# A change to a kernel

A Trainium2 kernel in raw Bass. Each change is traced through the code before it is run; then its result is given, and at the end why.

## The inputs

From the reference program:

~~~python
kernel_name = 'mk_conv_attn_hybrid_d2_conv_nchw256_r4_55dfe7'
~~~

The reference program's inputs, by name, type and shape:

~~~text
x: float32 [32, 64, 56, 56]
L0_conv_weight: float32 [64, 64, 3, 3]
L1_attn_W_q: float32 [64, 32]
L1_attn_W_k: float32 [64, 32]
L1_attn_W_v: float32 [64, 32]
L1_attn_W_o: float32 [32, 64]
L1_attn_b_o: float32 [64]
L1_ffn_Wr: float32 [64, 8]
L1_ffn_br: float32 [8]
L1_ffn_W1: float32 [8, 64, 64]
L1_ffn_b1: float32 [8, 64]
L1_ffn_g1: float32 [8, 64]
L1_ffn_be1: float32 [8, 64]
L1_ffn_m1: float32 [8, 64]
L1_ffn_v1: float32 [8, 64]
L1_ffn_W2: float32 [8, 64, 64]
L1_ffn_b2: float32 [8, 64]
L1_ffn_g2: float32 [8, 64]
L1_ffn_be2: float32 [8, 64]
L1_ffn_m2: float32 [8, 64]
L1_ffn_v2: float32 [8, 64]
L1_ffn_Wo: float32 [8, 64, 64]
L1_ffn_bo: float32 [8, 64]
~~~

## The kernel

This version passes the check below. Parts that the changes do not touch are left out, as marked.

~~~python
import numpy as np
import concourse.bass as bass
from concourse import mybir
from contextlib import ExitStack
F32, F32R = mybir.dt.float32, mybir.dt.float32r
ALU, ACT, AX = mybir.AluOpType, mybir.ActivationFunctionType, mybir.AxisListType
P = 128
C = 64
HW = 56
PAIRS = HW // 2
HALF = PAIRS * HW
S = 2 * HALF
U = 32
HID, EXP = 64, 8
EP = EXP // 2
CH = 4
CW = HALF // CH
CP = PAIRS // CH
QC = 8
QW = HALF // QC
KB = -(-S // P)
# ... lines 22 to 27 stand in the diff
AHEAD = 5
PADW = HW + 2
RB = -(-HALF // P)
RW = RB * P
SCALE = 1.0 / float(np.sqrt(U))
N_M0 = 4 * CH + AHEAD * MR * MC + AHEAD
# ... lines 34 to 53 stand in the diff
        if kind == "var":
            order.append((at + 5 + lag, "norms", "hi", (q,)))
        at += 2.5
    order += [(STATS_AT + 2.5 * m, "normalize", "stats", (m,)) for m in range(MC)]
    at = STATS_AT + 2.5 * MC
    order += [(at + 1, "normalize", "moments", ()), (at + 5 + lag, "normalize", "pair", ()), (at + 8 + lag, "normalize", "shift", ())]
    order += [(at + 12 + 4 * r + lag, "normalize", "pad", (r,)) for r in range(CH)]
    at = CONV_AT
    for kind, q in (("conv", 0), ("mean", 0), ("conv", 1), ("var", 0), ("mean", 1), ("conv", 2), ("var", 1), ("mean", 2),
                    ("conv", 3), ("var", 2), ("mean", 3), ("var", 3)):
        order.append((at + lag, "prepare", kind, (q,)))
        if kind == "var":
            order += [(at + 7 + 2 * n, "prepare", "proj", (q, n)) for n in range(4)]
        at += 3
    order += [(at + 5 + 3 * n + lag, "prepare", "values", (n,)) for n in range(2)]
    border = at + 12
    ahead = AHEAD * MR
    for b in range(KB):
        start, blocks, places, stage = (border, ahead, SLOT - 6 - border, "prepare") if b < ahead else (0.5, KB - ahead, border - 6, "attend")
        for m in range(MC):
            place = start + (b % ahead * MC + m) * places / (blocks * MC)
            order.append((place, stage, "max", (b, m)))
        if b % MR == MR - 1 or b == KB - 1:
            order.append((place + 1.3, stage, "blockmax", (b // MR,)))
            order.append((place + 2.6, stage, "negate", (b // MR,)))
            order.append((place + 4.2, stage, "row", (b // MR,)))
    return sorted(order, key=lambda entry: entry[0])
def rows_needed(c):
    return -(-(c + 1) * 2 * QW // (P * MR))
class Place:
    def __init__(self, slot, use, after):
        self.slot, self.use, self.after = slot, use, after
# ... lines 86 to 92 left out
    def count(self, per, n):
        return self.c * per + n if self.t is None else self.t * (2 * per) + (self.c * per + n)
    def number(self):
        return self.c if self.t is None else self.t * 2 + self.c
def wait(engine, semaphore, value):
    if not isinstance(value, int) or value > 0:
        engine.wait_ge(semaphore, value)
def wait_apart(engine, semaphore, value, passed):
    wait(engine, semaphore, value)
    engine.sem_inc(passed, 1)
def walk(engine, images, lag, step):
    order = timeline(lag)
    def slot(normalize, prepare, attend, norms):
        stages = {"normalize": normalize, "prepare": prepare, "attend": attend, "norms": norms}
        uses, after = {}, {}
        for _, stage, kind, args in order:
            if stages[stage] is not None:
                if kind in ("proj", "max", "row"):
                    uses[kind, args] = len(uses)
                elif kind == "blockmax":
                    after[kind, args] = uses["max", (min(args[0] * MR + MR, KB) - 1, MC - 1)] + 1
                elif kind == "score" and args[1] == 0:
                    needed = rows_needed(args[0]) - 1
                    after[kind, args] = 0 if needed < AHEAD else uses["row", (needed,)] + 1
        at = attend if attend is not None else norms
        for _, stage, kind, args in order:
            if stages[stage] is not None:
                place = Place(None if attend is None and norms is None else at, uses.get((kind, args)), after.get((kind, args)))
                step(stage, kind, stages[stage], place, *args)
# ... lines 122 to 132 left out
def attention_phase(nc, images, x, conv_w, w_q, w_k, w_v, w_o, b_o, ident_in, block_in, pair_in, t2_dram, hi_dram, lo_dram, ident, feat):
# ... lines 134 to 136 left out
    with ctx:
        def sb(name, shape, dt=F32):
            return ctx.enter_context(nc.sbuf_tensor(name, shape, dt))
        def sem(name):
            return ctx.enter_context(nc.semaphore(name))
# ... lines 142 to 148 left out
        wq_st, wk_st = sb("wq_st", [P, 4, U]), sb("wk_st", [P, 4, U])
        wv_st = sb("wv_st", [P, U])
        wo_st, den_st = sb("wo_st", [P, C]), sb("den_st", [P, C])
        bo_col = sb("bo_col", [P, 1])
        xin = sb("xin", [P, S])
        xpk = sb("xpk", [P, HALF])
        pad = sb("pad", [P, HW + 2, PADW], F32R)
        stats, mv, mv2 = sb("stats", [P, MC, 6]), sb("mv", [P, 2]), sb("mv2", [P, 2])
        gm, gsq, gvar, gln, gs, gb = (sb(n, [P, 2]) for n in ("gm", "gsq", "gvar", "gln", "gs", "gb"))
        tres, xn = sb("tres", [P, HALF]), sb("xn", [P, HALF])
        sq, rstd = sb("sq", [P, 2, CW]), sb("rstd", [P, 2, CW])
# ... lines 160 to 169 stand in the diff
        xn2 = sb("xn2", [P, HALF])
        sq2, rstd2 = sb("sq2", [P, 2, CW]), sb("rstd2", [P, 2, CW])
        hi, lo = sb("hi", [P, HALF], F32R), sb("lo", [P, HALF], F32R)
        pb = [ctx.enter_context(nc.psum_tensor(f"bank{j}", [P, 512], F32)) for j in range(8)]
        s_bank, o_bank, m_bank, x0, x1 = pb[0:3], pb[3], pb[4:6], pb[6], pb[7]
        conv_loaded, loaded_w, weights_ready, setup = sem("conv_loaded"), sem("loaded_w"), sem("weights_ready"), sem("setup")
        signs_ready, conv_turned, fills_done = sem("signs_ready"), sem("conv_turned"), sem("fills_done")
        x_loaded, xpk_loaded = sem("x_loaded"), sem("xpk_loaded")
        dve_chain, pool_chain, dve_passed, pool_passed = sem("dve_chain"), sem("pool_chain"), sem("dve_passed"), sem("pool_passed")
        moments_ready, pair_done, gvar_ready, gln_ready, gs_ready, gb_ready = (
            sem(n) for n in ("moments_ready", "pair_done", "gvar_ready", "gln_ready", "gs_ready", "gb_ready"))
        pad_hi, pad_lo = sem("pad_hi"), sem("pad_lo")
        conv_done, tres_ready, mean_done, cent_ready, sq_ready, var_done, rln_ready, rstd_ready, xn_ready, base_ready = (
            sem(n) for n in ("conv_done", "tres_ready", "mean_done", "cent_ready", "sq_ready", "var_done", "rln_ready", "rstd_ready", "xn_ready", "base_ready"))
        m_done, part_hi, m_used = sem("m_done"), sem("part_hi"), sem("m_used")
        v_done, v_ready = sem("v_done"), sem("v_ready")
        negmax_ready, row_done, row_ready = sem("negmax_ready"), sem("row_done"), sem("row_ready")
# ... lines 187 to 192 stand in the diff
                return tile[part, 0:S].rearrange("p (c a i) -> p c a i", a=2, i=QW)[:, q * CW // QW:(q + 1) * CW // QW, n, :]
            return tile[part, (n - 2) * HALF + q * CW:(n - 2) * HALF + (q + 1) * CW]
        def piece(tile, q):
            return tile[:, q * CW:(q + 1) * CW]
        with nc.Block() as block1:
            @block1.sync
            def _(sp):
                def load(dst, src):
                    sp.dma_start(dst, src).then_inc(loaded_w, 16)
                sp.dma_start(conv_raw[:], conv_w.rearrange("o i a b -> o i (a b)")).then_inc(conv_loaded, 16)
                load(ident[:], ident_in)
                load(block[:], block_in)
                load(pair[:], pair_in)
                for h in range(2):
                    rows = slice(h * C, (h + 1) * C)
                    for r in range(4):
                        load(wq_st[rows, r, :], w_q)
                        load(wk_st[rows, r, :], w_k)
# ... lines 211 to 218 stand in the diff
                        sp.wait_ge(pad_hi, image.count(CH, 0))
                        sp.wait_ge(pad_lo, image.count(CH, 0))
                        sp.wait_ge(tres_ready, image.count(CH, 0))
                    src = x_flat[bass.ds(n, 1)].rearrange("i c n -> (i c) n")
                    for h in range(2):
                        sp.dma_start(xin[h * C:(h + 1) * C, :], src).then_inc(x_loaded, 16)
                    for h in range(2):
                        sp.dma_start(xpk[h * C:(h + 1) * C, :].rearrange("c (r w) -> c r w", w=HW),
                                     x_rows[bass.ds(n, 1), h].rearrange("i c r w -> (i c) r w")).then_inc(xpk_loaded, 16)
                def store(image):
                    n, par = image.number(), image.parity
                    def to(dram):
                        return dram[bass.ds(n, 1)].rearrange("i a c n -> (i a c) n")
                    sp.wait_ge(t2_ready, image.count(4 * QC, 4 * QC))
                    sp.dma_start(to(t2_dram), t2[:, par, :]).then_inc(t2_stored, 16)
                    sp.wait_ge(hi_ready, image.count(CH, CH))
                    sp.dma_start(to(hi_dram), hi[:].bitcast(F32)).then_inc(hi_stored, 16)
                    sp.wait_ge(lo_ready, image.count(CH, CH))
                    sp.dma_start(to(lo_dram), lo[:].bitcast(F32)).then_inc(lo_stored, 16)
# ... lines 238 to 254 left out
            def _(gp):
                gp.memset(wo_st[:], 0.0).then_inc(fills_done, 1)
                gp.memset(den_st[:], 0.0)
                gp.memset(pad[:].bitcast(F32), 0.0)
                gp.memset(conv_st[:].bitcast(F32), 0.0)
                gp.memset(eps5[:], 1e-5)
                gp.memset(neg_max[:].bitcast(F32), 0.0)
                gp.memset(feat[:], 0.0)
                gp.memset(probs[:], 0.0)
# ... lines 264 to 276 stand in the diff
                        wait_apart(gp, pad_hi, im.count(CH, r + 1), pool_passed)
                        gp.tensor_scalar(xin[:, cols], xin[:, cols], gs[:, 0:1], gb[:, 0:1], ALU.mult, ALU.add).then_inc(pool_chain, 1)
                        gp.wait_ge(pool_chain, im.count(CH, 1 + r))
                        inner = pad[C:P, 1 + rows.start:1 + rows.stop, 1:1 + HW]
                        gp.tensor_tensor(inner, xin[C:P, cols].rearrange("c (h w) -> c h w", w=HW), inner.bitcast(F32), ALU.subtract).then_inc(pad_lo, 1)
                        gp.wait_ge(pad_lo, im.count(CH, r + 1))
                    elif (stage, kind) == ("prepare", "var"):
                        q, = a
                        gp.wait_ge(rstd_ready, im.count(CH, q + 1))
                        gp.tensor_tensor(piece(xn, q), piece(xn, q), rstd[:, q % 2, :], ALU.mult).then_inc(xn_ready, 1)
                        gp.wait_ge(xn_ready, im.count(CH, q + 1))
                        gp.tensor_tensor(piece(base[:, im.parity, :], q), piece(tres, q), piece(xn, q), ALU.add).then_inc(base_ready, 1)
                    elif (stage, kind) == ("norms", "var"):
                        q, = a
                        gp.wait_ge(rstd2_ready, im.count(CH, q + 1))
                        gp.tensor_tensor(piece(xn2, q), piece(xn2, q), rstd2[:, q % 2, :], ALU.mult).then_inc(xn2_ready, 1)
                        gp.wait_ge(xn2_ready, im.count(CH, q + 1))
                        gp.tensor_tensor(piece(feat, q), piece(feat, q), piece(xn2, q), ALU.add).then_inc(feat_ready, 1)
                        gp.wait_ge(hi_ready, im.count(CH, q + 1))
                        if q == 0:
                            wait(gp, lo_stored, im.count(16, 0))
                        gp.tensor_tensor(piece(lo, q), piece(xn2, q), piece(hi, q).bitcast(F32), ALU.subtract).then_inc(lo_ready, 1)
                walk(gp, images, 2.2, step)
            @block1.vector
# ... lines 301 to 311 stand in the diff
                v.tensor_scalar(conv_neg[:], conv_raw[:], 0.0, None, ALU.is_lt).then_inc(dve_chain, 1)
                v.tensor_scalar(conv_raw[:], conv_raw[:], 0.0, None, ALU.is_gt).then_inc(dve_chain, 1)
                dve.wait_ge(dve_chain, 2)
# ... lines 315 to 321 stand in the diff
                    dve.wait_ge(conv_turned, tap + 1)
                    v.tensor_copy(conv_st[:, dy, dx, 0:C], m_bank[tap % 2][:, 0:C])
                    v.tensor_copy(conv_st[:, dy + 1, dx, C:P], m_bank[tap % 2][:, 0:C]).then_inc(weights_ready, 1)
                def step(stage, kind, im, place, *a):
                    par = im.parity
                    if kind == "max":
                        b, m = a
                        dve.wait_ge(m_done, place.m(place.use + 1))
                        v.tensor_reduce(part_max[:, b, m:m + 1], m_bank[place.bank()][:, 0:MW], AX.X, ALU.max).then_inc(m_used, 1)
                    elif kind == "blockmax":
                        r, = a
                        blocks = slice(r * MR, min((r + 1) * MR, KB))
                        dve.wait_ge(m_used, place.m(place.after))
                        v.tensor_reduce(block_max[:, blocks], part_max[:, blocks, :], AX.X, ALU.max).then_inc(negmax_ready, 1)
                    elif kind == "negate":
                        r, = a
                        blocks = slice(r * MR, min((r + 1) * MR, KB))
                        dve.wait_ge(negmax_ready, im.count(2 * NMR, 2 * r + 1))
                        v.tensor_scalar(neg_max[:, KS + blocks.start:KS + blocks.stop], block_max[:, blocks], -1.0, None, ALU.mult).then_inc(negmax_ready, 1)
                    elif kind == "row":
                        r, = a
                        n0, n1 = r * MR * P, min((r + 1) * MR * P, S)
                        dve.wait_ge(m_done, place.m(place.use + 1))
                        v.tensor_copy(qs[par][KS:KS + 1, n0:n1], m_bank[place.bank()][KS:KS + 1, 0:n1 - n0]).then_inc(m_used, 1)
                    elif stage == "normalize":
# ... lines 347 to 351 left out
                        elif kind == "moments":
# ... lines 353 to 356 left out
                            v.scalar_tensor_tensor(mv2[:, 1:2], mv[:, 0:1], mv[:, 0:1], mv[:, 1:2], ALU.mult, ALU.add).then_inc(moments_ready, 1)
                        elif kind == "pair":
                            dve.wait_ge(pair_done, im.count(1, 1))
                            v.tensor_copy(gm[:], x0[:, 0:2]).then_inc(dve_chain, 1)
# ... lines 361 to 364 left out
                        elif kind == "shift":
# ... lines 366 to 369 left out
                    elif stage == "prepare":
                        if kind == "conv":
# ... lines 372 to 375 left out
                            v.tensor_tensor(piece(tres, q), x0[:, 0:CW], piece(xpk, q), ALU.add).then_inc(tres_ready, 1)
                        elif kind == "mean":
                            q, = a
                            dve.wait_ge(mean_done, im.count(CH, q + 1))
                            v.tensor_tensor(piece(xn, q), piece(tres, q), x0[:, 0:CW], ALU.subtract).then_inc(cent_ready, 1)
                        elif kind == "proj":
                            q, n = a
                            which = (qs, ks)[n // 2][par]
                            part = slice(U, 2 * U) if n < 2 else slice(2 * U, 3 * U)
                            dst, src = proj_cols(which, part, q, n), m_bank[place.bank()][part, 0:CW]
                            if n < 2:
                                src = src.rearrange("p (c i) -> p c i", i=QW)
                            dve.wait_ge(part_hi, im.count(4 * CH, 4 * q + n + 1))
                            v.tensor_tensor(dst, src, dst.bitcast(F32), ALU.subtract).then_inc(m_used, 1)
                    elif kind == "project":
                        c, = a
                        dve.wait_ge(proj_done, im.count(QC, c + 1))
                        if c == 0 and im.c:
                            wait(dve, t2_stored, im.count(16, -16))
                    elif kind == "divide":
                        c, n = a
                        cols = slice(c * QW, (c + 1) * QW)
                        if n < 2:
                            half = slice(n * QW // 2, (n + 1) * QW // 2)
                            v.reciprocal(rden[:, half], x1[:, QW + half.start:QW + half.stop]).then_inc(t2_ready, 1)
                            return
                        dve.wait_ge(t2_ready, im.count(4 * QC, 4 * c + n))
                        if n == 2:
                            v.tensor_tensor(onorm[:], x1[:, 0:QW], rden[:], ALU.mult).then_inc(t2_ready, 1)
                        else:
                            v.scalar_tensor_tensor(t2[:, par, cols], onorm[:], bo_col[:, 0:1], base[:, par, cols], ALU.add, ALU.add).then_inc(t2_ready, 1)
                    elif stage == "norms" and kind == "mean":
                        q, = a
                        if q == 0:
                            wait(dve, lo_ready, im.count(CH, 0))
                        dve.wait_ge(mean2_done, im.count(CH, q + 1))
                        v.tensor_tensor(piece(xn2, q), piece(t2[:, par, :], q), x1[:, 0:CW], ALU.subtract).then_inc(cent2_ready, 1)
                walk(dve, images, DVE_LAG, step)
            @block1.scalar
            def _(act):
# ... lines 416 to 418 left out
                def step(stage, kind, im, place, *a):
                    par = im.parity
                    if stage == "normalize":
                        if kind == "pair":
# ... lines 423 to 425 left out
                            s.activation(gs[:, 0:1], gln[:, 0:1], ACT.Exp, scale=-0.5).then_inc(gs_ready, 1)
                        elif kind == "pad":
                            r, = a
                            if r == 0:
                                act.wait_ge(gb_ready, im.count(1, 1))
                                wait(act, conv_done, im.count(CH, 0))
                            rows = slice(1 + r * HW // CH, 1 + (r + 1) * HW // CH)
                            cols = slice(r * S // CH, (r + 1) * S // CH)
                            s.activation(pad[:, rows, 1:1 + HW], xin[:, cols].rearrange("c (h w) -> c h w", w=HW), ACT.Identity,
                                         bias=gb[:, 0:1], scale=gs[:, 0:1]).then_inc(pad_hi, 1)
                    elif stage == "prepare":
                        if kind == "mean":
# ... lines 438 to 440 left out
                        elif kind == "var":
                            q, = a
                            act.wait_ge(var_done, im.count(CH, q + 1))
                            s.activation(rstd[:, q % 2, :], x0[:, 0:CW], ACT.Ln, bias=eps5[:]).then_inc(rln_ready, 1)
                            act.wait_ge(rln_ready, im.count(CH, q + 1))
                            s.activation(rstd[:, q % 2, :], rstd[:, q % 2, :], ACT.Exp, scale=-0.5).then_inc(rstd_ready, 1)
                        elif kind == "proj":
                            q, n = a
                            src = m_bank[place.bank()][0:KS, 0:CW]
                            if n < 2:
                                src = src.rearrange("p (c i) -> p c i", i=QW)
                            act.wait_ge(m_done, place.m(place.use + 1))
                            s.activation(proj_cols((qs, ks)[n // 2][par], slice(0, KS), q, n), src, ACT.Copy).then_inc(part_hi, 1)
                        elif kind == "values":
# ... lines 455 to 474 stand in the diff
                            s.activation(sq2[:, q % 2, :], piece(xn2, q), ACT.Square).then_inc(sq2_ready, 1)
                        elif kind == "var":
                            act.wait_ge(var2_done, im.count(CH, q + 1))
                            s.activation(rstd2[:, q % 2, :], x1[:, 0:CW], ACT.Ln, bias=eps5[:]).then_inc(rln2_ready, 1)
                            act.wait_ge(rln2_ready, im.count(CH, q + 1))
                            s.activation(rstd2[:, q % 2, :], rstd2[:, q % 2, :], ACT.Exp, scale=-0.5).then_inc(rstd2_ready, 1)
                        elif kind == "hi":
                            act.wait_ge(xn2_ready, im.count(CH, q + 1))
                            if q == 0:
                                wait(act, hi_stored, im.count(16, 0))
                            s.activation(piece(hi, q), piece(xn2, q), ACT.Copy).then_inc(hi_ready, 1)
                walk(act, images, 2.2, step)
# ... lines 487 to 493 stand in the diff
                        pe.wait_ge(weights_ready, tap - 1)
                    mm(m_bank[tap % 2][:, 0:C], conv_sign[:, tap, :, :].rearrange("o h i -> o (h i)"), ident[0:C, 0:C], start=True, stop=True).then_inc(conv_turned, 1)
                pe.wait_ge(weights_ready, 9)
                pe.wait_ge(setup, 1)
                def step(stage, kind, im, place, *a):
                    par = im.parity
                    if kind == "max":
# ... lines 501 to 503 left out
                        wait(pe, m_used, place.m(place.use - 1))
                        mm(m_bank[place.bank()][:, 0:MW], qs[par][0:KS, b * P:(b + 1) * P], ks[par][0:KS, m * MW:(m + 1) * MW], start=True, stop=True).then_inc(m_done, 1)
                    elif kind == "row":
                        r, = a
                        pe.wait_ge(negmax_ready, im.count(2 * NMR, 2 * r + 2))
                        wait(pe, m_used, place.m(place.use - 1))
                        for b in range(r * MR, min((r + 1) * MR, KB)):
                            last = mm(m_bank[place.bank()][0:KS + 1, b % MR * P:(b % MR + 1) * P], neg_max[:, b:b + KS + 1], ident_r[:], start=True, stop=True)
# ... lines 512 to 536 stand in the diff
                        if c == 0:
                            wait(pe, rln2_ready, im.count(CH, 0))
                        else:
                            pe.wait_ge(t2_ready, im.count(4 * QC, 4 * c - 1))
                        for n, weights in enumerate((wo_st, den_st)):
# ... lines 542 to 548 stand in the diff
                                pe.wait_ge(t2_ready, im.count(4 * QC, 4 * QC))
                            elif q == 1:
                                pe.wait_ge(cent2_ready, im.count(CH, 1))
                            else:
                                pe.wait_ge(rln2_ready, im.count(CH, q - 1))
                            mm(x1[:, 0:CW], block[:], piece(t2[:, par, :], q), start=True, stop=True).then_inc(mean2_done, 1)
                        elif kind == "var":
                            if q < 3:
# ... lines 557 to 560 left out
                            mm(x1[:, 0:CW], block[:], sq2[:, q % 2, :], start=True, stop=True).then_inc(var2_done, 1)
                    elif kind == "pair":
                        pe.wait_ge(moments_ready, im.count(1, 1))
                        wait(pe, v_ready, im.count(2, 0))
                        mm(x0[:, 0:2], pair[:], mv2[:], start=True, stop=True).then_inc(pair_done, 1)
                    elif kind == "conv":
# ... lines 567 to 572 left out
                        for r in range(4):
                            for dx in range(3):
                                top = 2 * CP * q + r
                                last = mm(x0[:, 0:CW].rearrange("p (r w) -> p r w", w=HW), conv_st[:, r, dx, :],
                                          pad[:, top:top + 2 * CP - 1:2, dx:dx + HW], start=r + dx == 0, stop=r + dx == 5)
                        last.then_inc(conv_done, 1)
                    elif kind == "mean":
# ... lines 580 to 583 left out
                        mm(x0[:, 0:CW], block[:], piece(tres, q), start=True, stop=True).then_inc(mean_done, 1)
                    elif kind == "var":
# ... lines 586 to 591 left out
                        mm(x0[:, 0:CW], block[:], sq[:, q % 2, :], start=True, stop=True).then_inc(var_done, 1)
                    elif kind == "proj":
# ... lines 594 to 596 left out
                        wait(pe, m_used, place.m(place.use - 1))
                        h, weights = n % 2, (wq_st, wk_st)[n // 2]
                        rows = slice(h * C, (h + 1) * C)
                        mm(m_bank[place.bank()][:, 0:CW], weights[rows].rearrange("p r u -> p (r u)"), xn[rows, q * CW:(q + 1) * CW], start=True, stop=True).then_inc(m_done, 1)
                    elif kind == "values":
# ... lines 602 to 607 left out
                        b0, b1 = (0, 13) if n == 0 else (13, KB)
                        for b in range(b0, b1):
                            at, end = b * P, min((b + 1) * P, S)
                            while at < end:
                                h, row = at // HALF, at % P
                                stop = min(end, (h + 1) * HALF, at + (P if row == 0 else 64 if row == 64 else 32))
                                last = mm(x0[row:row + stop - at, (b - b0) * U:(b - b0 + 1) * U], xn[h * C:(h + 1) * C, at - h * HALF:stop - h * HALF],
                                          wv_st[h * C:(h + 1) * C, :], start=True, stop=True)
                                at = stop
                        last.then_inc(v_done, 1)
# ... lines 618 to 620 left out
def expert_phase(nc, images, w_r, b_r, w1, b1, g1, be1, m1, v1, w2, b2, g2, be2, m2, v2, w3, b3, select_in,
# ... lines 622 to 625 left out
    with ctx:
        def sb(name, shape, dt=F32):
            return ctx.enter_context(nc.sbuf_tensor(name, shape, dt))
        def sem(name):
            return ctx.enter_context(nc.semaphore(name))
# ... lines 631 to 637 left out
        cols = {n: sb("col_" + n, [P, EP]) for n in ("b1", "g1", "be1", "m1", "v1", "b2", "g2", "be2", "m2", "v2")}
# ... lines 639 to 642 left out
        NB = 2 * RB
        logits, shifted, powers, gates = (sb(n, [P, NB, EXP]) for n in ("logits", "shifted", "powers", "gates"))
        top, total, inverse = sb("top", [P, NB]), sb("total", [P, NB]), sb("inverse", [P, NB])
# ... lines 646 to 652 left out
        pb = [ctx.enter_context(nc.psum_tensor(f"ebank{j}", [P, 2, 512], F32)) for j in range(4)]
        bank1, bank2, bank3, bank4 = pb
        loaded, filled, cols_ready, row_ready, chain, w_ready = (sem(n) for n in ("loaded2", "filled2", "cols_ready", "rows_ready2", "chain2", "w_ready2"))
        c2_ready, b3_done, logits_done, shift_ready, powers_ready, gates_ready, turned, turn_saved = (
            sem(n) for n in ("c2_ready", "b3_done", "logits_done", "shift_ready", "powers_ready", "gates_ready", "turned", "turn_saved"))
        half_done = sem("half_done")
        gate_done, gate_saved, gate_passed = sem("gate_done"), sem("gate_saved"), sem("gate_passed")
        xs_loaded, res_loaded, res_ready = sem("xs_loaded"), sem("res_loaded"), sem("res_ready")
        a_done, a_half, h1_ready, b_done, h2_ready, c_done, fin_ready, stored = (
            sem(n) for n in ("a_done", "a_half", "h1_ready", "b_done", "h2_ready", "c_done", "fin_ready", "out_stored"))
        TURN_BANKS = -(-NB // 4)
        with nc.Block() as block2:
            @block2.sync
            def _(sp):
                def load(dst, src):
                    sp.dma_start(dst, src).then_inc(loaded, 16)
                load(select[:], select_in)
                for h in range(2):
                    load(w1f[h * C:(h + 1) * C, :].rearrange("d (e h) -> d e h", h=HID), w1.rearrange("e d h -> d e h"))
                    load(wr_sb[h * C:(h + 1) * C, :], w_r)
                    load(w3f[h * C:(h + 1) * C, :, :], rows_of(w3)[h])
                    for name, src in (("b1", b1), ("g1", g1), ("be1", be1), ("m1", m1), ("v1", v1), ("b2", b2), ("g2", g2), ("be2", be2), ("m2", m2), ("v2", v2)):
                        sp.dma_start(cols[name][h * C:(h + 1) * C, :], src.rearrange("(e a) h -> a h e", a=2)[h], allow_slow_non_contiguous=True).then_inc(loaded, 16)
                load(b3f[:], b3)
                load(br_row[:], b_r.partition_broadcast(P))
                load(g2row[:], g2.rearrange("e k -> (e k)").partition_broadcast(P))
                load(v2row[:], v2.rearrange("e k -> (e k)").partition_broadcast(P))
                sp.wait_ge(filled, 1)
                for h in range(2):
                    load(w2f[h * C:(h + 1) * C, :, h * HID:(h + 1) * HID], rows_of(w2)[h])
# ... lines 683 to 689 left out
            def _(act):
# ... lines 691 to 698 left out
                s.activation(tmp["r1"][:], tmp["l1"][:], ACT.Exp, scale=-0.5)
                s.activation(tmp["r2"][:], tmp["l2"][:], ACT.Exp, scale=-0.5)
                s.activation(s2row[:], r2row[:], ACT.Exp, scale=-0.5).then_inc(row_ready, 1)
                act.wait_ge(shift_ready, 1)
                s.activation(powers[:], shifted[:], ACT.Exp).then_inc(powers_ready, 1)
            @block2.vector
            def _(dve):
# ... lines 706 to 716 left out
                for n in "12":
# ... lines 718 to 720 left out
                    link(v.tensor_tensor(tmp["c" + n][:], tmp["p" + n][:], cols["be" + n][:], ALU.add))
# ... lines 722 to 724 left out
                for e in range(EXP):
                    rows = slice((e % 2) * HID, (e % 2 + 1) * HID)
                    last = v.tensor_copy(c2_st[rows, e // 2, e:e + 1], tmp["c2"][rows, e // 2:e // 2 + 1])
                last.then_inc(c2_ready, 1)
                dve.wait_ge(b3_done, 1)
                v.tensor_tensor(b3w[:, 0, :], bank4[0:EXP, 0, 0:C], b3f[:], ALU.add)
                v.tensor_tensor(b3w[:, 1, :], bank4[0:EXP, 0, 0:C], b3f[:], ALU.add)
                dve.wait_ge(logits_done, 1)
                link(v.scalar_tensor_tensor(logits[:], bank4[:, 1, 0:NB * EXP].rearrange("p (b e) -> p b e", e=EXP), 1.0 / images,
                                            br_row[:].rearrange("p (b e) -> p b e", b=1).broadcast_to([P, NB, EXP]), ALU.mult, ALU.add))
# ... lines 735 to 737 left out
                link(v.tensor_reduce(total[:], powers[:], AX.X, ALU.add))
                link(v.reciprocal(inverse[:], total[:]))
# ... lines 740 to 745 left out
            def _(pe):
                mm = nc.tensor.matmul
                pe.wait_ge(c2_ready, 1)
                for e in range(EP):
                    last = mm(bank4[0:EXP, 0, 0:C], c2_st[:, e, :], w3f[:, e, :], start=e == 0, stop=e == EP - 1)
                last.then_inc(b3_done, 1)
                for b in range(NB):
                    if b == RB:
                        last.then_inc(half_done, 1)
                        pe.wait_ge(half_done, 1)
                    rows = slice(b // RB * C, (b // RB + 1) * C)
                    at = b % RB * P
                    last = mm(bank4[:, 1, b * EXP:(b + 1) * EXP], feat[rows, at:at + P], wr_sb[rows, :], start=True, stop=True)
                last.then_inc(logits_done, 1)
                pe.wait_ge(gates_ready, 1)
                for n in range(TURN_BANKS):
                    if n >= 2:
                        pe.wait_ge(turn_saved, n - 1)
                    for b in range(4 * n, min(4 * n + 4, NB)):
                        last = mm(bank3[0:EXP, n % 2, b % 4 * P:(b % 4 + 1) * P], gates[:, b, :], ident[:], start=True, stop=True)
                    last.then_inc(turned, 1)
        class Turn:
            def __init__(self, half, r, g=0):
                self.half, self.r, self.g = half, r, g
            def count(self, per, n):
                return self.half * (CH * groups * per) + self.r * (groups * per) + self.g * per + n
            def block_count(self, per, n):
                return self.half * (CH * per) + self.r * per + n
        def turns(engine, prologue, body):
            with engine.Fori(0, 2) as half:
                with engine.Fori(0, CH) as r:
                    if prologue is not None:
                        prologue(Turn(half, r))
                    with engine.Fori(0, groups) as g:
                        body(Turn(half, r, g))
        def part(dram, turn, j):
            return dram[bass.ds(turn.g * 4 + j, 1), bass.ds(turn.half, 1), :, bass.ds(turn.r * CW, CW)].rearrange("i a c n -> (i a c) n")
        with nc.Block() as block3:
# ... lines 784 to 796 left out
            def _(gp):
                def body(turn):
                    for p in range(2):
# ... lines 800 to 802 left out
                        gp.tensor_tensor(res[:, p, :], res[:, p, :], bias_w[:], ALU.add).then_inc(res_ready, 1)
                    for p in range(2):
                        gp.wait_ge(fin_ready, turn.count(2, p + 1))
                        for h in range(2):
                            dst = out_rows[bass.ds(turn.g * 4 + 2 * p + h, 1), bass.ds(turn.half, 1), :, bass.ds(turn.r * CP, CP), :]
# ... lines 808 to 811 left out
            def _(act):
                s = nc.scalar
                def prologue(turn):
                    act.wait_ge(fin_ready, turn.block_count(2 * groups, 0))
                    act.wait_ge(res_ready, turn.block_count(2 * groups, 0))
                    for e in range(EP + 1):
                        act.wait_ge(gate_done, turn.block_count(EP + 1, e + 1))
                        s.activation(gate_w[:, e, :] if e < EP else bias_w[:], bank4[:, e % 2, 0:CW], ACT.Copy).then_inc(gate_saved, 1)
                def body(turn):
                    for n in range(2 * EP):
                        act.wait_ge(a_half, turn.count(2 * EP, n + 1))
                        e = n % EP
                        s.activation(h1[:, n % 2, :, :], bank1[:, :, 0:CW], ACT.Relu, bias=tmp["c1"][:, e:e + 1], scale=tmp["s1"][:, e:e + 1]).then_inc(h1_ready, 1)
                turns(act, prologue, body)
            @block3.vector
            def _(dve):
# ... lines 828 to 838 left out
                def finish(turn, p):
# ... lines 840 to 843 left out
                    v.tensor_tensor(fin[:, p, :], bank3[:, p, 0:CW], res[:, p, :], ALU.add).then_inc(fin_ready, 1)
                turns(dve, None, body)
            @block3.tensor
            def _(pe):
                mm = nc.tensor.matmul
                def prologue(turn):
                    for e in range(EP + 1):
                        wait_apart(pe, gate_saved, turn.block_count(EP + 1, max(e - 1, 0)), gate_passed)
                        weights = select[:, e, :] if e < EP else b3w[:].rearrange("e a c -> e (a c)")
                        mm(bank4[:, e % 2, 0:CW], weights, gates_t[:, bass.ds(turn.half * RW + turn.r * CW, CW)], start=True, stop=True).then_inc(gate_done, 1)
                def body(turn):
                    for n in range(2 * EP + 2):
                        if n < 2 * EP:
# ... lines 857 to 860 left out
                            for j in range(2):
                                mm(bank1[:, j, 0:CW], w1h[:, e * P:(e + 1) * P], xs[:, 2 * p + j, :], start=True, stop=False)
                                last = mm(bank1[:, j, 0:CW], w1l[:, e * P:(e + 1) * P], xs[:, 2 * p + j, :], start=False, stop=True)
                            last.then_inc(a_half, 1)
# ... lines 865 to 867 left out
                        if 1 <= n <= 2 * EP:
# ... lines 869 to 871 left out
                            for j in range(2):
                                last = mm(bank2[:, j, 0:CW], w2f[:, m % EP, :], h1[:, m % 2, j, :], start=True, stop=True)
                            last.then_inc(b_done, 1)
                        if n >= 2:
# ... lines 876 to 880 left out
                            for j in range(2):
                                last = mm(bank3[j * C:(j + 1) * C, p, 0:CW], w3f[:, e, :], h2[:, m % 2, j, :], start=e == 0, stop=e == EP - 1)
                            if e == EP - 1:
                                last.then_inc(c_done, 1)
                turns(pe, prologue, body)
def build(nc, images, x, conv_w, w_q, w_k, w_v, w_o, b_o, w_r, b_r, w1, b1, g1, be1, m1, v1,
# ... lines 887 to 890 left out
    with nc.sbuf_tensor("ident", [P, P], F32) as ident, nc.sbuf_tensor("feat", [P, RW], F32) as feat:
        attention_phase(nc, images, x, conv_w, w_q, w_k, w_v, w_o, b_o, ident_in, block_in, pair_in, t2_dram, hi_dram, lo_dram, ident, feat)
        expert_phase(nc, images, w_r, b_r, w1, b1, g1, be1, m1, v1, w2, b2, g2, be2, m2, v2, w3, b3, select_in,
# ... lines 894 to 905 left out
def kernel(**inputs):
# ... lines 907 to 910 left out
    for name, a in [(n, inputs[n]) for n in INPUTS] + list(constants().items()):
        a = np.ascontiguousarray(a)
        arrays[f"in_{name}_dram"] = a
        args.append(nc.dram_tensor(f"in_{name}_dram", a.shape, F32, kind="ExternalInput").ap())
# ... lines 915 to 919 left out
~~~

## The check

Each version is built for the chip and then run in the instruction-level simulator with its race detector on. The run must end, and the outputs must be finite and agree with the reference within bounds. A version can fail by a data race, a semaphore race, a deadlock, NaN or inf, wrong values, a read of memory that it has not written, or a refusal by the build. The simulator fills memory that was never written with NaN and refuses most reads of bytes that still belong to an earlier tile.

## Change 1, to the kernel above

~~~diff
--- before.py
+++ after.py
@@ -22,6 +22,9 @@
 SP = KB * P
 MC = 7
 MW = S // MC
+VT = 3
+GROUPS = KB // VT
+NP = 8
 KS = 3 * U
 MR = 4
 NMR = -(-KB // MR)
@@ -34,20 +37,24 @@
 N_M = 4 * CH + KB * MC + NMR
 STEPS = KB + 1
 SLOT = QC * STEPS
+SUM_AFTER, VALUE_AFTER = 1.2, 4.3
 DVE_LAG = 0.0
 CONV_AT, NORMS_AT, STATS_AT = 3, 10, 85
 def timeline(lag):
     order = []
     for c in range(QC):
-        for k in range(0, KB, 2):
-            order.append((c * STEPS + k, "attend", "score", (c, k)))
-            if k + 1 < KB:
-                order.append((c * STEPS + k + 1, "attend", "score", (c, k + 1)))
-            order.append((c * STEPS + k + 3.1, "attend", "value", (c, k)))
-        end, stage = ((c + 1) * STEPS, "attend") if c + 1 < QC else (0, "norms")
-        order.append((end + 1.5, stage, "gather", (c,)))
-        order.append((end + 4 + lag, stage, "project", (c,)))
-        order += [(end + 5 + 1.4 * n + lag, stage, "divide", (c, n)) for n in range(4)]
+        start = c * STEPS
+        order += [(start + k, "attend", "score", (c, k)) for k in range(KB)]
+        for g in range(GROUPS + 1):
+            last = start + min(VT * g + VT - 1, KB - 1)
+            if g < GROUPS:
+                order.append((last + SUM_AFTER, "attend", "sum", (c, g)))
+            order.append((last + VALUE_AFTER, "attend", "value", (c, g)))
+        end = last + VALUE_AFTER
+        order.append((end + 1, "attend", "gather", (c,)))
+        order.append((end + 2 + lag, "attend", "project", (c,)))
+        order += [(end + 3 + 1.4 * n + lag, "attend", "divide", (c, n)) for n in range(4)]
+    order = [entry if entry[0] < SLOT + (lag if entry[2] in ("project", "divide") else 0) else (entry[0] - SLOT, "norms", *entry[2:]) for entry in order]
     at = NORMS_AT
     for kind, q in (("mean", 0), ("mean", 1), ("var", 0), ("mean", 2), ("var", 1), ("mean", 3), ("var", 2), ("var", 3)):
         order.append((at + lag, "norms", kind, (q,)))
@@ -160,10 +167,11 @@
         base = sb("base", [P, 2, HALF])
         qs = [sb(f"qs{j}", [P, SP], F32R) for j in range(2)]
         ks = [sb(f"ks{j}", [P, SP], F32R) for j in range(2)]
-        vs = [sb(f"vs{j}", [P, KB, C]) for j in range(2)]
+        vs = [sb(f"vs{j}", [P, KB, U]) for j in range(2)]
+        ones = sb("ones", [P, 2, U])
         part_max, block_max = sb("part_max", [P, KB, MC]), sb("block_max", [P, NMR * MR])
         neg_max = sb("neg_max", [P, KS + NMR * MR], F32R)
-        probs = sb("probs", [P, 4, 2 * QW])
+        probs, sums = sb("probs", [P, NP, 2 * QW]), sb("sums", [P, 2, 2 * QW])
         osb = sb("osb", [P, 2, 2 * QW])
         rden, onorm = sb("rden", [P, QW]), sb("onorm", [P, QW])
         t2 = sb("t2", [P, 2, HALF])
@@ -187,6 +195,7 @@
         s_done, p_ready, o_done, o_saved, proj_done, t2_ready = (sem(n) for n in ("s_done", "p_ready", "o_done", "o_saved", "proj_done", "t2_ready"))
         mean2_done, cent2_ready, sq2_ready, var2_done, rln2_ready, rstd2_ready, xn2_ready, feat_ready, hi_ready, lo_ready = (
             sem(n) for n in ("mean2_done", "cent2_ready", "sq2_ready", "var2_done", "rln2_ready", "rstd2_ready", "xn2_ready", "feat_ready", "hi_ready", "lo_ready"))
+        pair_summed, sum_ready = sem("pair_summed"), sem("sum_ready")
         t2_stored, hi_stored, lo_stored = sem("t2_stored"), sem("hi_stored"), sem("lo_stored")
         def proj_cols(tile, part, q, n):
             if n < 2:
@@ -211,8 +220,8 @@
                     load(wv_st[rows, :], w_v)
                     load(bo_col[rows, :], b_o.rearrange("(c a) -> c a", a=1))
                 sp.wait_ge(fills_done, 1)
-                load(wo_st[0:U, :], w_o)
-                load(wo_st[C:C + U, :], w_o)
+                for j in range(VT):
+                    load(wo_st[j * U:(j + 1) * U, :], w_o)
                 def fetch(image):
                     n = image.number()
                     if image.c or image.t is not None:
@@ -264,13 +273,20 @@
                 for j in range(2):
                     gp.memset(qs[j][:].bitcast(F32), 0.0)
                     gp.memset(ks[j][:].bitcast(F32), 0.0)
-                    gp.memset(vs[j][:, :, 0:U], 0.0)
-                    gp.memset(vs[j][:, :, U + 1:C], 0.0)
-                    last = gp.memset(vs[j][:, :, U:U + 1], 1.0)
+                    gp.memset(vs[j][:], 0.0)
+                last = gp.memset(ones[:], 1.0)
                 last.then_inc(fills_done, 1)
                 gp.wait_ge(fills_done, 3)
                 def step(stage, kind, im, place, *a):
-                    if kind == "pad":
+                    if kind == "sum":
+                        c, g = a
+                        n, total = c * KB + VT * g, sums[:, g % 2, :]
+                        gp.wait_ge(p_ready, im.count(QC * KB, n + 2))
+                        gp.tensor_tensor(total, probs[:, n % NP, :], probs[:, (n + 1) % NP, :], ALU.add).then_inc(pair_summed, 1)
+                        gp.wait_ge(pair_summed, im.count(QC * GROUPS, c * GROUPS + g + 1))
+                        gp.wait_ge(p_ready, im.count(QC * KB, n + 3))
+                        gp.tensor_tensor(total, total, probs[:, (n + 2) % NP, :], ALU.add).then_inc(sum_ready, 1)
+                    elif kind == "pad":
                         r, = a
                         rows = slice(r * HW // CH, (r + 1) * HW // CH)
                         cols = slice(r * S // CH, (r + 1) * S // CH)
@@ -301,11 +317,10 @@
             def _(dve):
                 v = nc.vector
                 dve.wait_ge(fills_done, 2)
-                v.memset(den_st[U:U + 1, :], 1.0)
-                v.memset(den_st[C + U:C + U + 1, :], 1.0)
+                v.memset(den_st[KS:KS + 1, :], 1.0)
+                v.memset(ones[S - (KB - 1) * P:P, 1, :], 0.0)
                 for j in range(2):
-                    v.memset(ks[j][KS:KS + 1, 0:S].bitcast(F32), 1.0)
-                    last = v.memset(vs[j][C:P, KB - 1, :], 0.0)
+                    last = v.memset(ks[j][KS:KS + 1, 0:S].bitcast(F32), 1.0)
                 last.then_inc(fills_done, 1)
                 dve.wait_ge(conv_loaded, 16)
                 by_tap = conv_raw[:].rearrange("o i t -> o t i")
@@ -315,7 +330,7 @@
                 for h in range(2):
                     last = v.tensor_tensor(conv_sign[:, :, h, :], by_tap, conv_neg[:].rearrange("o i t -> o t i"), ALU.subtract)
                 last.then_inc(signs_ready, 1)
-                dve.wait_ge(loaded_w, 16 * (3 + 2 * 10 + 2))
+                dve.wait_ge(loaded_w, 16 * (3 + 2 * 10 + VT))
                 v.tensor_copy(ident_r[:], ident[:]).then_inc(setup, 1)
                 for tap in range(9):
                     dy, dx = tap // 3, tap % 3
@@ -455,20 +470,20 @@
                             n, = a
                             act.wait_ge(v_done, im.count(2, n + 1))
                             b0, b1 = (0, 13) if n == 0 else (13, KB - 1)
-                            last = s.activation(vs[par][:, b0:b1, 0:U], x0[:, 0:(b1 - b0) * U].rearrange("p (b u) -> p b u", u=U), ACT.Copy)
+                            last = s.activation(vs[par][:, b0:b1, :], x0[:, 0:(b1 - b0) * U].rearrange("p (b u) -> p b u", u=U), ACT.Copy)
                             if n == 1:
-                                last = s.activation(vs[par][0:S - b1 * P, b1, 0:U], x0[0:S - b1 * P, (b1 - b0) * U:(b1 - b0 + 1) * U], ACT.Copy)
+                                last = s.activation(vs[par][0:S - b1 * P, b1, :], x0[0:S - b1 * P, (b1 - b0) * U:(b1 - b0 + 1) * U], ACT.Copy)
                             last.then_inc(v_ready, 1)
                     elif kind == "score":
                         c, k = a
                         n = c * KB + k
                         act.wait_ge(s_done, im.count(QC * KB, n + 1))
-                        s.activation(probs[:, n % 4, :], s_bank[n % 3][:, 0:2 * QW], ACT.Exp, scale=SCALE).then_inc(p_ready, 1)
+                        s.activation(probs[:, n % NP, :], s_bank[n % 3][:, 0:2 * QW], ACT.Exp, scale=SCALE).then_inc(p_ready, 1)
                     elif kind == "gather":
                         c, = a
                         act.wait_ge(o_done, im.count(QC, c + 1))
                         s.activation(osb[:, c % 2, :], o_bank[:, 0:2 * QW], ACT.Copy).then_inc(o_saved, 1)
-                    elif stage == "norms" and kind != "divide":
+                    elif stage == "norms" and kind in ("mean", "var", "hi"):
                         q, = a
                         if kind == "mean":
                             act.wait_ge(cent2_ready, im.count(CH, q + 1))
@@ -487,7 +502,7 @@
             @block1.tensor
             def _(pe):
                 mm = nc.tensor.matmul
-                pe.wait_ge(loaded_w, 16 * (3 + 2 * 10 + 2))
+                pe.wait_ge(loaded_w, 16 * (3 + 2 * 10 + VT))
                 pe.wait_ge(signs_ready, 1)
                 for tap in range(9):
                     if tap >= 2:
@@ -512,25 +527,27 @@
                         last.then_inc(m_done, 1)
                     elif kind == "score":
                         c, k = a
+                        n = c * KB + k
                         if k == 0:
                             wait(pe, m_used, place.m(place.after))
-                        if k % 2 and k >= 3:
-                            pe.wait_ge(p_ready, im.count(QC * KB, c * KB + k - 2))
-                        mm(s_bank[(c * KB + k) % 3][:, 0:2 * QW], ks[par][0:KS + 1, k * P:(k + 1) * P], qs[par][0:KS + 1, c * 2 * QW:(c + 1) * 2 * QW],
+                        wait(pe, p_ready, im.count(QC * KB, n - 2 if n > 2 else (n - 1 if n < 2 else -2)))
+                        mm(s_bank[n % 3][:, 0:2 * QW], ks[par][0:KS + 1, k * P:(k + 1) * P], qs[par][0:KS + 1, c * 2 * QW:(c + 1) * 2 * QW],
                            start=True, stop=True).then_inc(s_done, 1)
                     elif kind == "value":
-                        c, k = a
-                        if k == 0:
+                        c, g = a
+                        n = c * KB + VT * g
+                        if g == 0:
                             wait(pe, o_saved, im.count(QC, c))
-                        pe.wait_ge(p_ready, im.count(QC * KB, c * KB + min(k + 2, KB)))
-                        for h in range(2):
-                            half = slice(h * C, (h + 1) * C)
-                            if k + 1 < KB:
-                                mm(o_bank[half, 0:2 * QW], vs[par][:, k + h, :], probs[:, (c * KB + k + h) % 4, :], start=k == 0, stop=False)
-                            else:
-                                last = mm(o_bank[half, h * QW:(h + 1) * QW], vs[par][:, k, :], probs[:, (c * KB + k) % 4, h * QW:(h + 1) * QW], start=False, stop=True)
-                        if k + 1 == KB:
-                            last.then_inc(o_done, 1)
+                        if g < GROUPS:
+                            pe.wait_ge(sum_ready, im.count(QC * GROUPS, c * GROUPS + g + 1))
+                            for j in range(VT):
+                                mm(o_bank[j * U:(j + 1) * U, 0:2 * QW], vs[par][:, VT * g + j, :], probs[:, (n + j) % NP, :],
+                                   start=g == 0, stop=g == GROUPS - 1 and j > 0)
+                            mm(o_bank[KS:P, 0:2 * QW], ones[:, 0, :], sums[:, g % 2, :], start=g == 0, stop=False)
+                        else:
+                            pe.wait_ge(p_ready, im.count(QC * KB, n + 1))
+                            mm(o_bank[0:U, 0:2 * QW], vs[par][:, KB - 1, :], probs[:, n % NP, :], start=False, stop=True)
+                            mm(o_bank[KS:P, 0:2 * QW], ones[:, 1, :], probs[:, n % NP, :], start=False, stop=True).then_inc(o_done, 1)
                     elif kind == "project":
                         c, = a
                         pe.wait_ge(o_saved, im.count(QC, c + 1))
@@ -542,7 +559,7 @@
                             for h in range(2):
                                 last = mm(x1[h * C:(h + 1) * C, n * QW:(n + 1) * QW], weights[:], osb[:, c % 2, h * QW:(h + 1) * QW], start=True, stop=True)
                         last.then_inc(proj_done, 1)
-                    elif stage == "norms" and kind != "divide":
+                    elif stage == "norms" and kind in ("mean", "var", "hi"):
                         q, = a
                         if kind == "mean":
                             if q == 0:
~~~

### Trace

1. Hunks in order.
- Constants: `VT = 3`, `GROUPS = 25 // 3 = 8`, `NP = 8`, `SUM_AFTER = 1.2`, `VALUE_AFTER = 4.3`.
- `timeline`: scores at `start + k`; "sum" and "value" per group of three; entries past `SLOT = 8 * 26 = 208` move to stage "norms".
- SBUF: `vs` becomes [P, 25, 32], `ones` [P, 2, 32] is new, `probs` has 8 slots, `sums` [P, 2, 392] is new.
- Semaphores `pair_summed` and `sum_ready` are new.
- Loads: `wo_st` filled three times; `loaded_w` counts use `VT`.
- GpSimd: fills of `vs` and `ones`, and a new "sum" step.
- VectorE: `den_st` row 96 and `ones[64:128, 1]`.
- ScalarE: `vs` writes, `probs[n % NP]`, norms filter.
- TensorE: score wait on every block, grouped value matmuls into four quadrants of `o_bank`, norms filter.

2. Fills and loads. `ones` is set to 1.0 by GpSimd, whose last fill raises `fills_done` to 2. VectorE waits for 2, zeroes partitions 64..127 of `ones[:, 1, :]` (S − 24·128 = 64), then raises it to 3. TensorE waits for `setup`, which VectorE raises later. Every new name is written before its first read. Load count: 3 + 2·(8+1+1) + 3 matches the DMAs issued.

3. Do padding keys leak into the sums? Block 24 has only 64 real keys. Its rows 64..127 of `vs` stay at the fill value 0, and `ones[:, 1, :]` is zero there. `ks` padding is zero, so those exponentials are finite. The groups cover only blocks 0..23. No leak.

4. Are the quadrant groups legal in `o_bank`? Outputs start at partitions 0, 32, 64 and 96, 392 fp32 columns = 1568 bytes, within one bank. The Trainium skill's PSUM page gives the zero region as the bank × the quadrants written, so each `start=g == 0` clears only its own quadrant. Block 24 adds to quadrants 0 and 3 with `start=False`. `osb` rows 0..95 meet three copies of `w_o`, and row 96 meets `den_st[96] = 1`. The arithmetic is right.

5. Score banks. For n > 2 the wait is `p_ready` ≥ n−2, meaning score n−3, the last user of bank n%3, is consumed. At an image boundary 200 % 3 = 2: n=0 reuses the bank of 198 (needs 199, offset −1), n=1 that of 199 (offset 0), n=2 that of 197 (offset −2). All three match the expression.

6. `probs` ring. Group g's value sits at place 3g+6.3; slot of k=3g is rewritten by score 3g+8. Middle trip g=3: value at 15.3, score 17 at 17. Across chunks, k=21 is reused by k'=4 at place 30, after value 27.3. Block 24 is reused at 33, after 28.3. 200 % 8 = 0 keeps the ring continuous. GpSimd's reads precede the value through `sum_ready`. TensorE matmuls complete in program order per the skill's tensor page, so `s_done` for the later score covers them.

7. `sums` ring. Sum g writes `sums[g % 2]` after `p_ready` n+2, so score 3g+1 has completed. The reader g−2 stands at 3g+0.3, before it on TensorE. For g=1 of the next chunk, the reader g=7 is at 1.3 and the wait needs k=4. Ordered.

8. Space: `probs` +6272, `sums` +3136, `ones` +256, `vs` −6400 gives +3264 bytes per partition. Several tensors are in omitted lines, so no exact total can be formed.

9. Does the blocking order on GpSimd fit the new dependency? Previously no attention value waited on GpSimd. Now TensorE does: `pe.wait_ge(sum_ready, im.count(QC * GROUPS, c * GROUPS + g + 1))`. GpSimd's "norms","var" step contains `gp.wait_ge(hi_ready, im.count(CH, q + 1))`. `hi_ready` is raised by ScalarE in step "hi", placed at `at + 5 + lag`, five places after the "var" step it serves.

10. Numbers, both queues with lag 2.2. From `NORMS_AT = 10` with 2.5 per entry: mean0 10, mean1 12.5, var0 15. So GpSimd runs norms var0 at 17.2, and ScalarE runs hi0 at 22.2. In chunk c=0 of the attended image, sums sit at 3g+3.2: g=4 at 15.2, g=5 at 18.2. GpSimd order is therefore sum 4, var0, sum 5.

11. TensorE order near there: score 21 at 21, value (0,5) at 20−3+4.3 = 21.3 (last = 17), score 22 at 22. ScalarE order: score 21, score 22 at 22, hi0 at 22.2.

12. Follow the waits in the first slot holding attend and norms together. GpSimd, in var0, writes `xn2` and `feat`, then waits for `hi_ready` of q=0, before it may issue sum 5. TensorE waits at value (0,5) for the sixth `sum_ready`, before it may issue score 22. ScalarE waits at score 22 for `s_done` 23, before it may issue hi0. This is GpSimd → ScalarE → TensorE → GpSimd, a cycle.

13. Could anything break it? `hi_ready` comes only from the ScalarE "hi" activation, `sum_ready` only from GpSimd's second add, and `s_done` only from TensorE's score matmul. Scores, sums and values carry no lag, so TensorE's own lag is irrelevant. Engine queues run in program order for these waits. The `walk` lines that form slots are left out, but the `stages` dictionary and parity-doubled `t2` and `base` show norms of one image running beside attend of the next in the same sorted order.

14. Other changed places. Group 7 and block 24 of c=7 move to norms at 1.3 and 2.3, with `vs[par]` not yet rewritten, since "values" comes after the `CONV_AT` sequence. Project c=0 at 30.3+lag still follows norms var3 at 27.5+lag. The "norms" filters now exclude gather and project, which are handled earlier anyway.

15. Weighing: the values, banks and rings hold. The three-engine cycle does not depend on timing and arises in the first slot with attend and norms both active. The forecast is a hang, before any output can be compared. The leftover doubt is the unseen slot construction and space.

Verdict before the run: it deadlocks (chance of passing: 4 in 100).

### Result

The version deadlocked.

~~~text
DeadlockException: Deadlock detected!
simulate(): machine quiescent with 23 timeline(s) still parked — deadlock:
  Core 0: ACT waits for PE, PE waits for PL, PL waits for ACT.
  The program has branches, so an instruction said to be still to come may never run.
  Core 0: ACT is stuck at I-8309 (Activation, kernel.py:481): s_done (Sem139) is 222 and must be >= 223. PE I-13505 (Matmult, kernel.py:534) adds 1 on each pass of its loop, and PE is stuck in that loop at I-13817; 999 more instructions would add to it.
  Core 0: PE is stuck at I-13817 (Matmult, kernel.py:544): sum_ready (Sem156) is 69 and must be >= 70. PL I-674 (TensorTensor, kernel.py:288) adds 1 on each pass of its loop, and PL is stuck in that loop at I-735; 319 more instructions would add to it.
  Core 0: PL is stuck at I-735 (RegisterAlu, just before kernel.py:31
~~~

## Trying a fix

Step 12 found it: ACT misses `s_done` 223 (200 + 23), PE misses `sum_ready` 70 (64 + 6), and PL waits for ACT; its line is cut. GpSimd's `hi_ready` wait and `lo` subtraction must move to "hi", behind the intervening sums.

~~~diff
--- before.py
+++ after.py
@@ -309,4 +309,6 @@
                         gp.wait_ge(xn2_ready, im.count(CH, q + 1))
                         gp.tensor_tensor(piece(feat, q), piece(feat, q), piece(xn2, q), ALU.add).then_inc(feat_ready, 1)
+                    elif (stage, kind) == ("norms", "hi"):
+                        q, = a
                         gp.wait_ge(hi_ready, im.count(CH, q + 1))
                         if q == 0:
~~~

Both engines now meet "hi" 0 at place 22.2, after GpSimd has issued sums 5 and 6 at 18.2 and 21.2, so ScalarE can pass score 22. Each count of `hi_ready` and `lo_ready` is unchanged, and the next image's `xn2` writes still wait for all four `lo_ready` increments. The build and the first image's scores already got through, so space is no longer in doubt. A race or a second cycle in the new rings, or in lines left out, remains possible. Chance of passing: 84 in 100.

The patched version passed the check.

The run confirms that the cycle is gone and that no race or second cycle showed in the new rings; the patched version was not run on a chip. The patch cures the fault and keeps the whole change. It gives up only the early place of the `lo` subtraction: `lo` for q = 2 now follows norms var 3 on GpSimd. GpSimd's printed `pad_hi` and `rstd_ready` waits share their producers' places and need no mending.

## Why change 1 failed

The rule comes from the code: a wait holds back everything later on its engine, so a wait placed before its producer is safe only while nothing that the producer needs stands behind it. Before the change no score or value matmul waited for GpSimd's sums, which protected the early `hi_ready` wait.

A chip would hang too. The Trainium skill's page on debugging hangs lists unsatisfiable semaphore waits as a cause, and this cycle is independent of timing. The chip case is not run.

The trace in hindsight. The forecast was right. Steps 9 to 12 decided it, and their places recount correctly. One side remark is false, without effect on the forecast: step 14 says that gather and project are handled earlier anyway, but ScalarE's `step` has no branch for "project", and TensorE's has none for "gather". On ScalarE the narrower filter also keeps out the "value" entries of c=7, now in stage "norms", whose two arguments would not fit `q, = a`. Step 13 rested on the left-out part of `walk` for the overlap of norms and attend; the result settles that doubt, as the stall falls in the second image. Step 8 left the space total open; the version reached the simulator, so it fitted. The ring and bank closures of steps 4 to 7 agree with the run of the patched version, which keeps those lines.

To carry over. When a change makes one engine's scheduled loop depend on a second engine, list every wait already in that second engine's steps and compare its place with the place of the step that satisfies it. A wait issued earlier than its producer's slot can close a cycle through the new dependency.
